# A change to a kernel

A Trainium2 kernel in Tile for eight cores. Each change is traced through the code before it is run; then its result is given, and at the end why.

## The reference

~~~python
import numpy as np
import jax
import jax.numpy as jnp
def _softmax(x, axis=-1):
    return jax.nn.softmax(x, axis=axis)
def _gelu(x):
    return jax.nn.gelu(x, approximate=True)
def _silu(x):
    return jax.nn.silu(x)
def _sigmoid(x):
    return jax.nn.sigmoid(x)
def _layernorm(x, axis=-1, eps=1e-5):
    m = jnp.mean(x, axis=axis, keepdims=True)
    v = jnp.var(x, axis=axis, keepdims=True)
    return (x - m) / jnp.sqrt(v + eps)
def _scatter_add(tgt, idx, src, axis=0):
    return tgt.at[idx].add(src)
def _segment_sum(src, seg, n):
    return jax.ops.segment_sum(src, seg, n)
kernel_name = 'mk_conv_seq_d1_conv_nchw512_a78a9c'
def setup_float32(seed: int = 0):
    np.random.seed(seed)
    _w = jnp.asarray
    def _rec_inputs():
        import jax
        import jax.numpy as jnp
        _gk = jax.random.key(0)
        x = -0.000125 + 0.9999 * jax.random.normal(jax.random.fold_in(_gk, 1), (4, 512, 128, 128), jnp.float32)
        return x
    x = _rec_inputs()
    def _L0_conv_setup():
        import jax, jax.numpy as jnp
        import numpy as np
        B, C, H, W = (4, 512, 128, 128)
        CQ = C // 8
        key = jax.random.key(0)
        ks = jax.random.split(key, 8)
        s = 0.05
        return {'x': jax.random.normal(ks[0], (B, C, H, W), jnp.float32), 'Wq': jax.random.normal(ks[1], (CQ, C), jnp.float32) * s, 'bq': jax.random.normal(ks[2], (CQ,), jnp.float32) * s, 'Wk': jax.random.normal(ks[3], (CQ, C), jnp.float32) * s, 'bk': jax.random.normal(ks[4], (CQ,), jnp.float32) * s, 'Wv': jax.random.normal(ks[5], (C, C), jnp.float32) * s, 'bv': jax.random.normal(ks[6], (C,), jnp.float32) * s, 'gamma': jax.random.uniform(ks[7], (1,), jnp.float32)}
    _L0_conv_all = _L0_conv_setup()
    _L0_conv_in = {k: v for k, v in _L0_conv_all.items() if k in ('Wq', 'bq', 'Wk', 'bk', 'Wv', 'bv', 'gamma', )}
    del _L0_conv_all
    return {
        "x": x,
        "L0_conv_Wq": _L0_conv_in["Wq"],
        "L0_conv_bq": _L0_conv_in["bq"],
        "L0_conv_Wk": _L0_conv_in["Wk"],
        "L0_conv_bk": _L0_conv_in["bk"],
        "L0_conv_Wv": _L0_conv_in["Wv"],
        "L0_conv_bv": _L0_conv_in["bv"],
        "L0_conv_gamma": _L0_conv_in["gamma"],
    }
def reference_float32(x, L0_conv_Wq, L0_conv_bq, L0_conv_Wk, L0_conv_bk, L0_conv_Wv, L0_conv_bv, L0_conv_gamma):
    import jax
    import jax.numpy as jnp
    def _L0_conv_ref(x, Wq, bq, Wk, bk, Wv, bv, gamma):
        import jax, jax.numpy as jnp
        import numpy as np
        B, C, H, W = (4, 512, 128, 128)
        CQ = C // 8
        q = jnp.einsum('oc,bchw->bohw', Wq, x) + bq[None, :, None, None]
        k = jnp.einsum('oc,bchw->bohw', Wk, x) + bk[None, :, None, None]
        v = jnp.einsum('oc,bchw->bohw', Wv, x) + bv[None, :, None, None]
        h = x.shape[2]
        energy_H = jnp.einsum('bchw,bciw->bhwi', q, k)
        diag = jnp.eye(h, dtype=bool)[:, None, :]
        energy_H = jnp.where(diag, -jnp.inf, energy_H)
        energy_W = jnp.einsum('bchw,bchj->bhwj', q, k)
        attn = jax.nn.softmax(jnp.concatenate([energy_H, energy_W], axis=-1), axis=-1)
        attn_H, attn_W = (attn[..., :h], attn[..., h:])
        out = jnp.einsum('bciw,bhwi->bchw', v, attn_H)
        out = out + jnp.einsum('bchj,bhwj->bchw', v, attn_W)
        return gamma[0] * out + x
    def _gn(v, G=32, eps=1e-5):
        B_, C_, H_, W_ = v.shape
        g = v.reshape(B_, G, C_ // G, H_, W_)
        m = jnp.mean(g, axis=(2, 3, 4), keepdims=True)
        s = jnp.var(g, axis=(2, 3, 4), keepdims=True)
        return ((g - m) / jnp.sqrt(s + eps)).reshape(v.shape)
    def _ln_c(v, eps=1e-6):
        m = jnp.mean(v, axis=1, keepdims=True)
        s = jnp.var(v, axis=1, keepdims=True)
        return (v - m) / jnp.sqrt(s + eps)
    def _ln_t(v, eps=1e-5):
        m = jnp.mean(v, axis=-1, keepdims=True)
        s = jnp.var(v, axis=-1, keepdims=True)
        return (v - m) / jnp.sqrt(s + eps)
    def _to_tokens(v):
        B_, C_, H_, W_ = v.shape
        return v.reshape(B_, C_, H_ * W_).transpose(0, 2, 1)
    def _from_tokens(t, like):
        B_, C_, H_, W_ = like.shape
        return t.transpose(0, 2, 1).reshape(B_, C_, H_, W_)
    x = _L0_conv_ref(x, L0_conv_Wq, L0_conv_bq, L0_conv_Wk, L0_conv_bk, L0_conv_Wv, L0_conv_bv, L0_conv_gamma)
    return x
_drawn_inputs = setup_float32
def setup_float32(seed=0):
    import zlib
    import numpy as np
    out = dict(_drawn_inputs(seed))
    spreads = {}
    factors = {}
    for name, (base, spread) in spreads.items():
        noise = np.random.default_rng([zlib.crc32(name.encode()), seed]).standard_normal(out[name].shape)
        drawn = base * np.exp(spread * noise) if base else spread * noise
        out[name] = jnp.asarray(drawn.astype(out[name].dtype))
    for name, factor in factors.items():
        out[name] = (out[name] * factor).astype(out[name].dtype)
    return out
def setup_inputs():
    return {k: jnp.asarray(v).astype(jnp.bfloat16) for k, v in setup_float32(0).items()}
def reference(**inputs):
    out = reference_float32(**{k: v.astype(jnp.float32) for k, v in inputs.items()})
    return jax.tree.map(lambda v: v.astype(jnp.bfloat16), out)
~~~

## The kernel

This version passes the check below.

~~~python
import concourse.bass as bass
from concourse import mybir
from concourse.libnrt import logical_to_physical_core_id, get_dma_mask_from_physical, PhysicalAddress
from concourse.masks import make_identity
BF = mybir.dt.bfloat16
F32 = mybir.dt.float32
ACTF = mybir.ActivationFunctionType
ALU = mybir.AluOpType
AX = mybir.AxisListType
GROUPS = [list(range(8))]
def input_shard_spec():
    return {"x": (None, None, ("core_a", "core_b", "hbm"), None)}
def kernel(tc, ins, outs):
    nc = tc.nc
    x, out = ins["x"], outs[0]
    pid = nc.sync.partition_id()
    P = 128
    def gather(land, z, stream):
        with tc.collective(replica_groups=GROUPS, shared_outs=[land[:]], sems=1,
                           stream=stream, alternate_barrier_sems=True) as cc:
            for arm in tc.SwitchCoreId([mybir.EngineType.Pool], n=256):
                r = arm.logical % 8
                me = arm.pa.phys
                def phys(s):
                    return logical_to_physical_core_id(arm.logical - r + s, arm.node_id_4) % 128
                if r == 0:
                    cc.wait_entry_barrier(synchronizes=[])
                    n = sum(get_dma_mask_from_physical(phys(s), me).bit_count() for s in range(1, 8))
                    cc.wait_inc(cc.sems[0], n, acquire=[land[:]])
                else:
                    pa = PhysicalAddress.from_phys(phys(0))
                    cc.remote_dma(land[:, r - 1], z[:], remote_sem=cc.sems[0], pid=pa.pnc, routing_id=pa.rid,
                                  dma_engine_mask=get_dma_mask_from_physical(me, phys(0)))
    def alltoall(dst, src, pattern, stream="x"):
        with tc.collective(replica_groups=GROUPS, shared_outs=[dst], sems=1, stream=stream) as cc:
            inc = cc.remote_dma_broadcast_einops(dst, src, remote_sem=cc.sems[0], rearrange=pattern)
            cc.wait_inc(cc.sems[0], inc, acquire=[dst])
    with (
        tc.sbuf_pool(name="const", bufs=1) as cp,
        tc.sbuf_pool(name="xp", bufs=2) as xp,
        tc.sbuf_pool(name="vp", bufs=2) as vp,
        tc.sbuf_pool(name="single", bufs=1) as sp,
        tc.sbuf_pool(name="small", bufs=2) as mp,
        tc.sbuf_pool(name="work", bufs=2) as wp,
        tc.sbuf_pool(name="land", bufs=2) as lp,
        tc.psum_pool(name="big", bufs=4) as pb,
        tc.psum_pool(name="pe", bufs=2) as pe,
        tc.psum_pool(name="pt", bufs=2) as pt,
    ):
        xt = {}
        def load_x(b):
            t = xp.tile([P, 4, 2048], BF, name="xs")
            for k in range(4):
                nc.sync.dma_start(out=t[:, k], in_=x[b, k * P:(k + 1) * P].rearrange("p h w -> p (h w)"))
            xt[b] = t
        ident = cp.tile([P, P], BF, name="ident")
        make_identity(nc, ident[:])
        negid = cp.tile([P, P], BF, name="negid")
        nc.vector.tensor_scalar_mul(negid[:], ident[:], -1e30)
        wqkT = cp.tile([P, 4, P], BF, name="wqkT")
        wvT = cp.tile([P, 4, 512], BF, name="wvT")
        bqk = cp.tile([P, 1], F32, name="bqk")
        gam = cp.tile([P, 1], F32, name="gam")
        gbv = cp.tile([P, 4], F32, name="gbv")
        with tc.sbuf_pool(name="wl", bufs=1) as wl:
            wqk = wl.tile([P, 512], BF, name="wqk")
            wv = wl.tile([P, 4, 512], BF, name="wv")
            bqkb = wl.tile([P, 1], BF, name="bqkb")
            gamb = wl.tile([P, 1], BF, name="gamb")
            bvb = wl.tile([P, 4], BF, name="bvb")
            nc.scalar.dma_start(out=wqk[0:64], in_=ins["L0_conv_Wq"][:, :])
            nc.scalar.dma_start(out=wqk[64:128], in_=ins["L0_conv_Wk"][:, :])
            load_x(0)
            nc.scalar.dma_start(out=wv[:], in_=ins["L0_conv_Wv"].rearrange("(m p) c -> p m c", p=P))
            with nc.allow_non_contiguous_dma(reason="small"):
                nc.scalar.dma_start(out=bqkb[0:64], in_=ins["L0_conv_bq"].rearrange("(p o) -> p o", o=1))
                nc.scalar.dma_start(out=bqkb[64:128], in_=ins["L0_conv_bk"].rearrange("(p o) -> p o", o=1))
                nc.scalar.dma_start(out=bvb[:], in_=ins["L0_conv_bv"].rearrange("(m p) -> p m", p=P))
                nc.scalar.dma_start(out=gamb[:], in_=ins["L0_conv_gamma"].rearrange("(p o) -> p o", o=1).broadcast_to([P, 1]))
            nc.vector.tensor_copy(bqk[:], bqkb[:])
            nc.vector.tensor_copy(gam[:], gamb[:])
            nc.vector.tensor_scalar(gbv[:], bvb[:], gam[:], None, op0=ALU.mult)
            tq = pt.tile([P, 4, P], BF, name="tps")
            for k in range(4):
                nc.tensor.transpose(tq[:, k], wqk[:, k * P:(k + 1) * P], ident[:])
            nc.vector.tensor_copy(wqkT[:], tq[:])
            for k in range(4):
                tv = pt.tile([P, 4, P], BF, name="tps")
                for m in range(4):
                    nc.tensor.transpose(tv[:, m], wv[:, m, k * P:(k + 1) * P], ident[:])
                nc.vector.tensor_copy(wvT[:, k].rearrange("p (m c) -> p m c", m=4), tv[:])
        for b in range(4):
            xs = xt[b]
            if b + 1 < 4:
                load_x(b + 1)
            qrow = sp.tile([64, 2048], BF, name="qrow")
            qks = sp.tile([64, 2, 8, 16, 16], BF, name="qks")
            qkc = sp.tile([64, 2, 8, 16, 16], BF, name="qkc")
            for g in range(4):
                ps = pb.tile([P, 512], F32, name="big")
                for k in range(4):
                    nc.tensor.matmul(ps[:], wqkT[:, k], xs[:, k, g * 512:(g + 1) * 512], start=(k == 0), stop=(k == 3))
                nc.vector.tensor_scalar(qrow[:, g * 512:(g + 1) * 512], ps[0:64], bqk[0:64], None, op0=ALU.add)
                for t in range(2):
                    nc.vector.tensor_scalar(
                        qks[:, t, :, :, g * 4:(g + 1) * 4].rearrange("p s w h -> p h s w"),
                        ps[64 * t:64 * t + 64].rearrange("p (h s w) -> p h s w", h=4, s=8),
                        bqk[64 * t:64 * t + 64], None, op0=ALU.add)
            alltoall(qkc[:].rearrange("p t r w h -> p t (r w h)"), qks[:].rearrange("p t r w h -> p t (r w h)"),
                     "R p t (S e) -> S p t (R e)")
            vrow = vp.tile([P, 16, 512], BF, name="vrow")
            for h in range(16):
                ps = pb.tile([P, 512], F32, name="big")
                for k in range(4):
                    nc.tensor.matmul(ps[:], xs[:, k, h * P:(h + 1) * P], wvT[:, k], start=(k == 0), stop=(k == 3))
                nc.scalar.activation(vrow[:, h], ps[:], ACTF.Copy, scale=gam[:])
            vo = sp.tile([P, 16, 516], BF, name="vo")
            alltoall(vo[:, :, 0:512], vrow[:], "R (S w) h c -> S (R h) w c")
            prow = sp.tile([P, 16, P], BF, name="prow")
            nmw = mp.tile([P, 16], F32, name="nmw")
            lw = mp.tile([P, 16], F32, name="lw")
            for g in range(4):
                e = pe.tile([P, 4, P], F32, name="e")
                for i in range(4):
                    h = 4 * g + i
                    kr = qks[:, 1, :, :, h].rearrange("p s w -> p (s w)")
                    nc.tensor.matmul(e[:, i], qrow[:, h * P:(h + 1) * P], kr, start=True, stop=True)
                nc.vector.tensor_reduce(nmw[:, 4 * g:4 * g + 4], e[:], axis=AX.X, op=ALU.max, negate=True)
                for i in range(4):
                    h = 4 * g + i
                    nc.scalar.activation(prow[:, h], e[:, i], ACTF.Exp, bias=nmw[:, h:h + 1], accum_out=lw[:, h:h + 1])
            nc.vector.memset(vo[:, :, 515:516], 0.0)
            lh = mp.tile([P, 16], F32, name="lh")
            for g in range(4):
                qcg = wp.tile([64, 4, 8, 16], BF, name="qcg")
                nc.vector.tensor_copy(qcg[:], qkc[:, 0, :, 4 * g:4 * g + 4, :].rearrange("p r w h -> p w r h"))
                e = pe.tile([P, 4, P], F32, name="e")
                nc.tensor.matmul(e[:], negid[:], ident[:].unsqueeze(1).broadcast_to([P, 4, P]), start=True, stop=False)
                for i in range(4):
                    w = 4 * g + i
                    nc.tensor.matmul(e[:, i], qcg[:, i].rearrange("p r h -> p (r h)"), qkc[:, 1, :, w, :], start=False, stop=(i == 3))
                nc.vector.tensor_reduce(vo[:, 4 * g:4 * g + 4, 512], e[:], axis=AX.X, op=ALU.max, negate=True)
                pc = wp.tile([P, 4, P], BF, name="pc")
                for i in range(4):
                    w = 4 * g + i
                    nc.scalar.activation(pc[:, i], e[:, i], ACTF.Exp, bias=vo[:, w, 512:513], accum_out=lh[:, w:w + 1])
                tp = pt.tile([P, 4, P], BF, name="tps")
                for i in range(4):
                    nc.tensor.transpose(tp[:, i], pc[:, i], ident[:])
                pct = wp.tile([P, 4, P], BF, name="pct")
                nc.vector.tensor_copy(pct[:], tp[:])
                for i in range(4):
                    w = 4 * g + i
                    ps = pb.tile([P, 512], F32, name="big")
                    nc.tensor.matmul(ps[:], pct[:, i], vo[:, w, 0:512], start=True, stop=True)
                    if i % 2:
                        nc.scalar.copy(vo[:, w, 0:512], ps[:])
                    else:
                        nc.vector.tensor_copy(vo[:, w, 0:512], ps[:])
            nc.vector.tensor_copy(vo[:, :, 513], lh[:])
            nc.vector.tensor_tensor(vo[:, :, 514], lh[:], vo[:, :, 513], op=ALU.subtract)
            ohr = sp.tile([P, 16, 516], BF, name="ohr")
            alltoall(ohr[:], vo[:], "R (S h) w c -> S (R w) h c")
            nmr = ohr[:, :, 512]
            lhr = mp.tile([P, 16], F32, name="lhr")
            nc.vector.tensor_tensor(lhr[:], ohr[:, :, 513], ohr[:, :, 514], op=ALU.add)
            nm = mp.tile([P, 16], F32, name="nm")
            ab = mp.tile([P, 2, 16], F32, name="ab")
            den = mp.tile([P, 2, 16], F32, name="den")
            rl = mp.tile([P, 16], F32, name="rl")
            nc.vector.tensor_tensor(nm[:], nmr, nmw[:], op=ALU.min)
            nc.vector.tensor_tensor(ab[:, 0], nm[:], nmr, op=ALU.subtract)
            nc.vector.tensor_tensor(ab[:, 1], nm[:], nmw[:], op=ALU.subtract)
            nc.scalar.activation(ab[:], ab[:], ACTF.Exp)
            nc.vector.tensor_tensor(den[:, 0], ab[:, 0], lhr[:], op=ALU.mult)
            nc.vector.tensor_tensor(den[:, 1], ab[:, 1], lw[:], op=ALU.mult)
            nc.vector.tensor_tensor(rl[:], den[:, 0], den[:, 1], op=ALU.add)
            nc.vector.reciprocal(rl[:], rl[:])
            nc.vector.tensor_tensor(ab[:], ab[:], rl[:].unsqueeze(1).broadcast_to([P, 2, 16]), op=ALU.mult)
            for g in range(4):
                dg = wp.tile([P, 4, P], BF, name="dg")
                tp = pt.tile([P, 4, P], BF, name="tps")
                for i in range(4):
                    h = 4 * g + i
                    nc.vector.tensor_scalar(dg[:, i], ident[:], ab[:, 0, h:h + 1], None, op0=ALU.mult)
                    nc.vector.tensor_scalar(prow[:, h], prow[:, h], ab[:, 1, h:h + 1], None, op0=ALU.mult)
                    nc.tensor.transpose(tp[:, i], prow[:, h], ident[:])
                pwt = wp.tile([P, 4, P], BF, name="pwt")
                nc.scalar.copy(pwt[:], tp[:])
                z = wp.tile([P, 4, 512], BF, name="z")
                for m in range(4):
                    ps = pb.tile([P, 512], F32, name="big")
                    for i in range(4):
                        h = 4 * g + i
                        nc.tensor.matmul(ps[:, i * P:(i + 1) * P], vrow[:, h, m * P:(m + 1) * P], pwt[:, i], start=True, stop=False)
                        nc.tensor.matmul(ps[:, i * P:(i + 1) * P], ohr[:, h, m * P:(m + 1) * P], dg[:, i], start=False, stop=True)
                    nc.vector.scalar_tensor_tensor(z[:, m], ps[:], gbv[:, m:m + 1], xs[:, m, g * 512:(g + 1) * 512], op0=ALU.add, op1=ALU.add)
                land = lp.tile([P, 7, 4, 512], BF, name="land")
                gather(land, z, f"z{g % 2}")
                for r in range(8):
                    ov = out[b].rearrange("(k p) h w -> p k (h w)", p=P)
                    src = z[:] if r == 0 else land[:, r - 1]
                    nc.sync.dma_start(out=ov[:, :, r * 2048 + g * 512:r * 2048 + (g + 1) * 512], in_=src,
                                      cond=(pid == 0), cond_hint=True)
~~~

## The check

Each version is built for the chip and then run in the instruction-level simulator with its race detector on. The run must end, and the outputs must be finite and agree with the reference within bounds. A version can fail by a data race, a semaphore race, a deadlock, NaN or inf, wrong values, a read of memory that it has not written, or a refusal by the build. The simulator fills memory that was never written with NaN and refuses most reads of bytes that still belong to an earlier tile. Tile gives a tile its slot at its first write; tiles of one tag take their slots in the order in which the code first writes them, while other ready work may be reordered; a deadlock over slots is found when the kernel is built.

## Change 1, to the kernel above

~~~diff
--- before.py
+++ after.py
@@ -1,4 +1,3 @@
-import concourse.bass as bass
 from concourse import mybir
 from concourse.libnrt import logical_to_physical_core_id, get_dma_mask_from_physical, PhysicalAddress
 from concourse.masks import make_identity
@@ -8,15 +7,15 @@
 ALU = mybir.AluOpType
 AX = mybir.AxisListType
 GROUPS = [list(range(8))]
+P = 128
 def input_shard_spec():
     return {"x": (None, None, ("core_a", "core_b", "hbm"), None)}
 def kernel(tc, ins, outs):
     nc = tc.nc
     x, out = ins["x"], outs[0]
     pid = nc.sync.partition_id()
-    P = 128
     def gather(land, z, stream):
-        with tc.collective(replica_groups=GROUPS, shared_outs=[land[:]], sems=1,
+        with tc.collective(replica_groups=GROUPS, shared_outs=[land], sems=1,
                            stream=stream, alternate_barrier_sems=True) as cc:
             for arm in tc.SwitchCoreId([mybir.EngineType.Pool], n=256):
                 r = arm.logical % 8
@@ -26,19 +25,22 @@
                 if r == 0:
                     cc.wait_entry_barrier(synchronizes=[])
                     n = sum(get_dma_mask_from_physical(phys(s), me).bit_count() for s in range(1, 8))
-                    cc.wait_inc(cc.sems[0], n, acquire=[land[:]])
+                    cc.wait_inc(cc.sems[0], n, acquire=[land])
                 else:
                     pa = PhysicalAddress.from_phys(phys(0))
-                    cc.remote_dma(land[:, r - 1], z[:], remote_sem=cc.sems[0], pid=pa.pnc, routing_id=pa.rid,
+                    cc.remote_dma(land[:, r - 1], z, remote_sem=cc.sems[0], pid=pa.pnc, routing_id=pa.rid,
                                   dma_engine_mask=get_dma_mask_from_physical(me, phys(0)))
-    def alltoall(dst, src, pattern, stream="x"):
-        with tc.collective(replica_groups=GROUPS, shared_outs=[dst], sems=1, stream=stream) as cc:
-            inc = cc.remote_dma_broadcast_einops(dst, src, remote_sem=cc.sems[0], rearrange=pattern)
-            cc.wait_inc(cc.sems[0], inc, acquire=[dst])
+    def alltoall(*moves):
+        with tc.collective(replica_groups=GROUPS, shared_outs=[m[0] for m in moves], sems=len(moves), stream="x") as cc:
+            incs = [cc.remote_dma_broadcast_einops(d, s, remote_sem=cc.sems[i], rearrange=pat)
+                    for i, (d, s, pat) in enumerate(moves)]
+            for i, (d, s, pat) in enumerate(moves):
+                cc.wait_inc(cc.sems[i], incs[i], acquire=[d])
     with (
         tc.sbuf_pool(name="const", bufs=1) as cp,
-        tc.sbuf_pool(name="xp", bufs=2) as xp,
-        tc.sbuf_pool(name="vp", bufs=2) as vp,
+        tc.sbuf_pool(name="xp", bufs=3) as xp,
+        tc.sbuf_pool(name="vp", bufs=3) as vp,
+        tc.sbuf_pool(name="dbl", bufs=2) as dp,
         tc.sbuf_pool(name="single", bufs=1) as sp,
         tc.sbuf_pool(name="small", bufs=2) as mp,
         tc.sbuf_pool(name="work", bufs=2) as wp,
@@ -47,75 +49,118 @@
         tc.psum_pool(name="pe", bufs=2) as pe,
         tc.psum_pool(name="pt", bufs=2) as pt,
     ):
-        xt = {}
-        def load_x(b):
-            t = xp.tile([P, 4, 2048], BF, name="xs")
-            for k in range(4):
-                nc.sync.dma_start(out=t[:, k], in_=x[b, k * P:(k + 1) * P].rearrange("p h w -> p (h w)"))
-            xt[b] = t
+        xt, vt, vot, oht, pr, pctt = {}, {}, {}, {}, {}, {}
+        qkt = sp.tile([P, 2, 8, 16, 16], BF, name="qkt")
+        qks, qkc = qkt[0:64], qkt[64:128]
         ident = cp.tile([P, P], BF, name="ident")
-        make_identity(nc, ident[:])
         negid = cp.tile([P, P], BF, name="negid")
-        nc.vector.tensor_scalar_mul(negid[:], ident[:], -1e30)
         wqkT = cp.tile([P, 4, P], BF, name="wqkT")
         wvT = cp.tile([P, 4, 512], BF, name="wvT")
         bqk = cp.tile([P, 1], F32, name="bqk")
         gam = cp.tile([P, 1], F32, name="gam")
         gbv = cp.tile([P, 4], F32, name="gbv")
-        with tc.sbuf_pool(name="wl", bufs=1) as wl:
-            wqk = wl.tile([P, 512], BF, name="wqk")
-            wv = wl.tile([P, 4, 512], BF, name="wv")
-            bqkb = wl.tile([P, 1], BF, name="bqkb")
-            gamb = wl.tile([P, 1], BF, name="gamb")
-            bvb = wl.tile([P, 4], BF, name="bvb")
-            nc.scalar.dma_start(out=wqk[0:64], in_=ins["L0_conv_Wq"][:, :])
-            nc.scalar.dma_start(out=wqk[64:128], in_=ins["L0_conv_Wk"][:, :])
-            load_x(0)
-            nc.scalar.dma_start(out=wv[:], in_=ins["L0_conv_Wv"].rearrange("(m p) c -> p m c", p=P))
-            with nc.allow_non_contiguous_dma(reason="small"):
-                nc.scalar.dma_start(out=bqkb[0:64], in_=ins["L0_conv_bq"].rearrange("(p o) -> p o", o=1))
-                nc.scalar.dma_start(out=bqkb[64:128], in_=ins["L0_conv_bk"].rearrange("(p o) -> p o", o=1))
-                nc.scalar.dma_start(out=bvb[:], in_=ins["L0_conv_bv"].rearrange("(m p) -> p m", p=P))
-                nc.scalar.dma_start(out=gamb[:], in_=ins["L0_conv_gamma"].rearrange("(p o) -> p o", o=1).broadcast_to([P, 1]))
-            nc.vector.tensor_copy(bqk[:], bqkb[:])
-            nc.vector.tensor_copy(gam[:], gamb[:])
-            nc.vector.tensor_scalar(gbv[:], bvb[:], gam[:], None, op0=ALU.mult)
-            tq = pt.tile([P, 4, P], BF, name="tps")
-            for k in range(4):
-                nc.tensor.transpose(tq[:, k], wqk[:, k * P:(k + 1) * P], ident[:])
-            nc.vector.tensor_copy(wqkT[:], tq[:])
-            for k in range(4):
-                tv = pt.tile([P, 4, P], BF, name="tps")
-                for m in range(4):
-                    nc.tensor.transpose(tv[:, m], wv[:, m, k * P:(k + 1) * P], ident[:])
-                nc.vector.tensor_copy(wvT[:, k].rearrange("p (m c) -> p m c", m=4), tv[:])
-        for b in range(4):
+        bqkb = cp.tile([P, 1], BF, name="bqkb")
+        gamb = cp.tile([P, 1], BF, name="gamb")
+        bvb = cp.tile([P, 4], BF, name="bvb")
+        def load_x(b):
+            t = xp.tile([P, 2, 4, 1024], BF, name="xs")
+            for G in range(2):
+                for k in range(0, 4, 2):
+                    nc.sync.dma_start(out=t[:, G, k:k + 2], in_=x[b, k * P:(k + 2) * P, 8 * G:8 * G + 8].rearrange("(k p) h w -> p k (h w)", p=P))
+            xt[b] = t
+        sa = vp.tile([P, 16, 256], BF, name="vrow")
+        sb = vp.tile([P, 16, 256], BF, name="vrow")
+        wqk = sb[:, 0:2].rearrange("p a c -> p (a c)")
+        wv = sa[:].rearrange("p (m a) c -> p m (a c)", m=4)[:, :, 0:512]
+        nc.scalar.dma_start(out=wqk[0:64], in_=ins["L0_conv_Wq"][:, :])
+        nc.scalar.dma_start(out=wqk[64:128], in_=ins["L0_conv_Wk"][:, :])
+        load_x(0)
+        nc.scalar.dma_start(out=wv, in_=ins["L0_conv_Wv"].rearrange("(m p) c -> p m c", p=P))
+        with nc.allow_non_contiguous_dma(reason="small"):
+            nc.scalar.dma_start(out=bqkb[0:64], in_=ins["L0_conv_bq"].rearrange("(p o) -> p o", o=1))
+            nc.scalar.dma_start(out=bqkb[64:128], in_=ins["L0_conv_bk"].rearrange("(p o) -> p o", o=1))
+            nc.scalar.dma_start(out=bvb[:], in_=ins["L0_conv_bv"].rearrange("(m p) -> p m", p=P))
+            nc.scalar.dma_start(out=gamb[:], in_=ins["L0_conv_gamma"].rearrange("(p o) -> p o", o=1).broadcast_to([P, 1]))
+        make_identity(nc, ident[:])
+        nc.vector.tensor_scalar_mul(negid[:], ident[:], -1e30)
+        nc.vector.tensor_copy(bqk[:], bqkb[:])
+        nc.vector.tensor_copy(gam[:], gamb[:])
+        nc.vector.tensor_scalar(gbv[:], bvb[:], gam[:], None, op0=ALU.mult)
+        tq = pt.tile([P, 4, P], BF, name="tps")
+        for k in range(4):
+            nc.tensor.transpose(tq[:, k], wqk[:, k * P:(k + 1) * P], ident[:])
+        nc.vector.tensor_copy(wqkT[:], tq[:])
+        for k in range(4):
+            tv = pt.tile([P, 4, P], BF, name="tps")
+            for m in range(4):
+                nc.tensor.transpose(tv[:, m], wv[:, m, k * P:(k + 1) * P], ident[:])
+            nc.vector.tensor_copy(wvT[:, k].rearrange("p (m c) -> p m c", m=4), tv[:])
+        def qk_proj(b):
             xs = xt[b]
-            if b + 1 < 4:
-                load_x(b + 1)
             qrow = sp.tile([64, 2048], BF, name="qrow")
-            qks = sp.tile([64, 2, 8, 16, 16], BF, name="qks")
-            qkc = sp.tile([64, 2, 8, 16, 16], BF, name="qkc")
             for g in range(4):
                 ps = pb.tile([P, 512], F32, name="big")
                 for k in range(4):
-                    nc.tensor.matmul(ps[:], wqkT[:, k], xs[:, k, g * 512:(g + 1) * 512], start=(k == 0), stop=(k == 3))
-                nc.vector.tensor_scalar(qrow[:, g * 512:(g + 1) * 512], ps[0:64], bqk[0:64], None, op0=ALU.add)
+                    nc.tensor.matmul(ps[:], wqkT[:, k], xs[:, g // 2, k, (g % 2) * 512:(g % 2) * 512 + 512], start=(k == 0), stop=(k == 3))
+                nc.scalar.activation(qrow[:, g * 512:(g + 1) * 512], ps[0:64], ACTF.Identity, bias=bqk[0:64])
                 for t in range(2):
                     nc.vector.tensor_scalar(
                         qks[:, t, :, :, g * 4:(g + 1) * 4].rearrange("p s w h -> p h s w"),
                         ps[64 * t:64 * t + 64].rearrange("p (h s w) -> p h s w", h=4, s=8),
                         bqk[64 * t:64 * t + 64], None, op0=ALU.add)
-            alltoall(qkc[:].rearrange("p t r w h -> p t (r w h)"), qks[:].rearrange("p t r w h -> p t (r w h)"),
-                     "R p t (S e) -> S p t (R e)")
-            vrow = vp.tile([P, 16, 512], BF, name="vrow")
-            for h in range(16):
-                ps = pb.tile([P, 512], F32, name="big")
-                for k in range(4):
-                    nc.tensor.matmul(ps[:], xs[:, k, h * P:(h + 1) * P], wvT[:, k], start=(k == 0), stop=(k == 3))
-                nc.scalar.activation(vrow[:, h], ps[:], ACTF.Copy, scale=gam[:])
-            vo = sp.tile([P, 16, 516], BF, name="vo")
-            alltoall(vo[:, :, 0:512], vrow[:], "R (S w) h c -> S (R h) w c")
+            pr[b] = [qrow]
+        def v_proj(u):
+            b, f = u // 2, u % 2
+            xs = xt[b]
+            vt[u] = vp.tile([P, 16, 256], BF, name="vrow")
+            for h2 in range(8):
+                ps = pb.tile([P, 2, 256], F32, name="big")
+                for i in range(2):
+                    h = 2 * h2 + i
+                    for k in range(4):
+                        nc.tensor.matmul(ps[:, i], xs[:, h // 8, k, (h % 8) * P:(h % 8 + 1) * P], wvT[:, k, 256 * f:256 * f + 256],
+                                         start=(k == 0), stop=(k == 3))
+                nc.scalar.activation(vt[u][:, 2 * h2:2 * h2 + 2], ps[:], ACTF.Copy, scale=gam[:])
+        def mv_qk():
+            return (qkc.rearrange("p t r w h -> p t (r w h)"), qks.rearrange("p t r w h -> p t (r w h)"),
+                    "R p t (S e) -> S p t (R e)")
+        def mv_v(u):
+            vot[u] = dp.tile([P, 16, 256], BF, name="vo")
+            return (vot[u][:], vt[u][:], "R (S w) h c -> S (R h) w c")
+        def mv_o(u):
+            oht[u] = dp.tile([P, 16, 256], BF, name="ohr")
+            return (oht[u][:], vot[u][:], "R (S h) w c -> S (R w) h c")
+        def mv_st(b):
+            sr = mp.tile([P, 16, 4], BF, name="sr")
+            pr[b].append(sr)
+            return (sr[:], pr[b][2][:], "R (S h) w c -> S (R w) h c")
+        def col_weights(b):
+            pct = sp.tile([P, 16, P], BF, name="pct")
+            sc = mp.tile([P, 16, 4], BF, name="sc")
+            lh = mp.tile([P, 16], F32, name="lh")
+            nc.vector.memset(sc[:, :, 3:4], 0.0)
+            for g in range(4):
+                qcg = wp.tile([P, 4, 8, 16], BF, name="qcg")[64:128]
+                nc.vector.tensor_copy(qcg, qkc[:, 0, :, 4 * g:4 * g + 4, :].rearrange("p r w h -> p w r h"))
+                e = pe.tile([P, 4, P], F32, name="e")
+                nc.tensor.matmul(e[:], negid[:], ident[:].unsqueeze(1).broadcast_to([P, 4, P]), start=True, stop=False)
+                for i in range(4):
+                    w = 4 * g + i
+                    nc.tensor.matmul(e[:, i], qcg[:, i].rearrange("p r h -> p (r h)"), qkc[:, 1, :, w, :], start=False, stop=(i == 3))
+                nc.vector.tensor_reduce(sc[:, 4 * g:4 * g + 4, 0], e[:], axis=AX.X, op=ALU.max, negate=True)
+                pc = wp.tile([P, 4, P], BF, name="pc")
+                for i in range(4):
+                    w = 4 * g + i
+                    nc.scalar.activation(pc[:, i], e[:, i], ACTF.Exp, bias=sc[:, w, 0:1], accum_out=lh[:, w:w + 1])
+                tp = pt.tile([P, 4, P], BF, name="tps")
+                for i in range(4):
+                    nc.tensor.transpose(tp[:, i], pc[:, i], ident[:])
+                nc.scalar.copy(pct[:, 4 * g:4 * g + 4], tp[:])
+            nc.vector.tensor_copy(sc[:, :, 1], lh[:])
+            nc.vector.tensor_tensor(sc[:, :, 2], lh[:], sc[:, :, 1], op=ALU.subtract)
+            pr[b] += [pct, sc]
+        def row_weights(b):
+            qrow = pr[b][0]
             prow = sp.tile([P, 16, P], BF, name="prow")
             nmw = mp.tile([P, 16], F32, name="nmw")
             lw = mp.tile([P, 16], F32, name="lw")
@@ -129,45 +174,27 @@
                 for i in range(4):
                     h = 4 * g + i
                     nc.scalar.activation(prow[:, h], e[:, i], ACTF.Exp, bias=nmw[:, h:h + 1], accum_out=lw[:, h:h + 1])
-            nc.vector.memset(vo[:, :, 515:516], 0.0)
-            lh = mp.tile([P, 16], F32, name="lh")
-            for g in range(4):
-                qcg = wp.tile([64, 4, 8, 16], BF, name="qcg")
-                nc.vector.tensor_copy(qcg[:], qkc[:, 0, :, 4 * g:4 * g + 4, :].rearrange("p r w h -> p w r h"))
-                e = pe.tile([P, 4, P], F32, name="e")
-                nc.tensor.matmul(e[:], negid[:], ident[:].unsqueeze(1).broadcast_to([P, 4, P]), start=True, stop=False)
-                for i in range(4):
-                    w = 4 * g + i
-                    nc.tensor.matmul(e[:, i], qcg[:, i].rearrange("p r h -> p (r h)"), qkc[:, 1, :, w, :], start=False, stop=(i == 3))
-                nc.vector.tensor_reduce(vo[:, 4 * g:4 * g + 4, 512], e[:], axis=AX.X, op=ALU.max, negate=True)
-                pc = wp.tile([P, 4, P], BF, name="pc")
-                for i in range(4):
-                    w = 4 * g + i
-                    nc.scalar.activation(pc[:, i], e[:, i], ACTF.Exp, bias=vo[:, w, 512:513], accum_out=lh[:, w:w + 1])
-                tp = pt.tile([P, 4, P], BF, name="tps")
-                for i in range(4):
-                    nc.tensor.transpose(tp[:, i], pc[:, i], ident[:])
-                pct = wp.tile([P, 4, P], BF, name="pct")
-                nc.vector.tensor_copy(pct[:], tp[:])
-                for i in range(4):
-                    w = 4 * g + i
-                    ps = pb.tile([P, 512], F32, name="big")
-                    nc.tensor.matmul(ps[:], pct[:, i], vo[:, w, 0:512], start=True, stop=True)
-                    if i % 2:
-                        nc.scalar.copy(vo[:, w, 0:512], ps[:])
-                    else:
-                        nc.vector.tensor_copy(vo[:, w, 0:512], ps[:])
-            nc.vector.tensor_copy(vo[:, :, 513], lh[:])
-            nc.vector.tensor_tensor(vo[:, :, 514], lh[:], vo[:, :, 513], op=ALU.subtract)
-            ohr = sp.tile([P, 16, 516], BF, name="ohr")
-            alltoall(ohr[:], vo[:], "R (S h) w c -> S (R w) h c")
-            nmr = ohr[:, :, 512]
+            pr[b] += [prow, nmw, lw]
+        def column(u):
+            pct, vo = pctt.get(u // 2) or pr[u // 2][1], vot[u]
+            for w2 in range(8):
+                ps = pb.tile([P, 2, 256], F32, name="big")
+                for i in range(2):
+                    w = 2 * w2 + i
+                    nc.tensor.matmul(ps[:, i], pct[:, w], vo[:, w], start=True, stop=True)
+                if w2 % 4 != 3:
+                    nc.scalar.copy(vo[:, 2 * w2:2 * w2 + 2], ps[:])
+                else:
+                    nc.vector.tensor_copy(vo[:, 2 * w2:2 * w2 + 2], ps[:])
+        def combine(b):
+            _, _, _, sr, prow, nmw, lw = pr[b]
             lhr = mp.tile([P, 16], F32, name="lhr")
-            nc.vector.tensor_tensor(lhr[:], ohr[:, :, 513], ohr[:, :, 514], op=ALU.add)
             nm = mp.tile([P, 16], F32, name="nm")
             ab = mp.tile([P, 2, 16], F32, name="ab")
             den = mp.tile([P, 2, 16], F32, name="den")
             rl = mp.tile([P, 16], F32, name="rl")
+            nmr = sr[:, :, 0]
+            nc.vector.tensor_tensor(lhr[:], sr[:, :, 1], sr[:, :, 2], op=ALU.add)
             nc.vector.tensor_tensor(nm[:], nmr, nmw[:], op=ALU.min)
             nc.vector.tensor_tensor(ab[:, 0], nm[:], nmr, op=ALU.subtract)
             nc.vector.tensor_tensor(ab[:, 1], nm[:], nmw[:], op=ALU.subtract)
@@ -177,28 +204,73 @@
             nc.vector.tensor_tensor(rl[:], den[:, 0], den[:, 1], op=ALU.add)
             nc.vector.reciprocal(rl[:], rl[:])
             nc.vector.tensor_tensor(ab[:], ab[:], rl[:].unsqueeze(1).broadcast_to([P, 2, 16]), op=ALU.mult)
-            for g in range(4):
-                dg = wp.tile([P, 4, P], BF, name="dg")
+            dg = sp.tile([P, 16, P], BF, name="dg")
+            pwt = sp.tile([P, 16, P], BF, name="pwt")
+            for g in range(4):
                 tp = pt.tile([P, 4, P], BF, name="tps")
                 for i in range(4):
                     h = 4 * g + i
-                    nc.vector.tensor_scalar(dg[:, i], ident[:], ab[:, 0, h:h + 1], None, op0=ALU.mult)
                     nc.vector.tensor_scalar(prow[:, h], prow[:, h], ab[:, 1, h:h + 1], None, op0=ALU.mult)
+                    nc.vector.tensor_scalar(dg[:, h], ident[:], ab[:, 0, h:h + 1], None, op0=ALU.mult)
                     nc.tensor.transpose(tp[:, i], prow[:, h], ident[:])
-                pwt = wp.tile([P, 4, P], BF, name="pwt")
-                nc.scalar.copy(pwt[:], tp[:])
-                z = wp.tile([P, 4, 512], BF, name="z")
-                for m in range(4):
+                nc.scalar.copy(pwt[:, 4 * g:4 * g + 4], tp[:])
+            pctt[b] = pr[b][1]
+            pr[b] = (dg, pwt)
+        def final(u, G):
+            b, f = u // 2, u % 2
+            ohr, xs, vrow = oht[u], xt[b], vt[u]
+            dg, pwt = pr[b]
+            for g in (2 * G, 2 * G + 1):
+                for m in range(2):
                     ps = pb.tile([P, 512], F32, name="big")
                     for i in range(4):
                         h = 4 * g + i
-                        nc.tensor.matmul(ps[:, i * P:(i + 1) * P], vrow[:, h, m * P:(m + 1) * P], pwt[:, i], start=True, stop=False)
-                        nc.tensor.matmul(ps[:, i * P:(i + 1) * P], ohr[:, h, m * P:(m + 1) * P], dg[:, i], start=False, stop=True)
-                    nc.vector.scalar_tensor_tensor(z[:, m], ps[:], gbv[:, m:m + 1], xs[:, m, g * 512:(g + 1) * 512], op0=ALU.add, op1=ALU.add)
-                land = lp.tile([P, 7, 4, 512], BF, name="land")
-                gather(land, z, f"z{g % 2}")
-                for r in range(8):
-                    ov = out[b].rearrange("(k p) h w -> p k (h w)", p=P)
-                    src = z[:] if r == 0 else land[:, r - 1]
-                    nc.sync.dma_start(out=ov[:, :, r * 2048 + g * 512:r * 2048 + (g + 1) * 512], in_=src,
-                                      cond=(pid == 0), cond_hint=True)
+                        nc.tensor.matmul(ps[:, i * P:(i + 1) * P], vrow[:, h, m * P:(m + 1) * P], pwt[:, h], start=True, stop=False)
+                        nc.tensor.matmul(ps[:, i * P:(i + 1) * P], ohr[:, h, m * P:(m + 1) * P], dg[:, h], start=False, stop=True)
+                    k = 2 * f + m
+                    xv = xs[:, G, k, (g % 2) * 512:(g % 2) * 512 + 512]
+                    nc.vector.scalar_tensor_tensor(xv, ps[:], gbv[:, k:k + 1], xv, op0=ALU.add, op1=ALU.add)
+        def emit(u, G):
+            b, f = u // 2, u % 2
+            zs = xt[b][:, G, 2 * f:2 * f + 2]
+            land = lp.tile([P, 7, 2, 1024], BF, name="land")
+            gather(land[:], zs, f"z{G}")
+            ov = out[b, 256 * f:256 * f + 256].rearrange("(k p) h w -> p k (h w)", p=P)
+            for r in range(8):
+                o = r * 2048 + G * 1024
+                nc.sync.dma_start(out=ov[:, :, o:o + 1024], in_=zs if r == 0 else land[:, r - 1], cond=(pid == 0), cond_hint=True)
+        qk_proj(0)
+        alltoall(mv_qk())
+        load_x(1)
+        v_proj(0)
+        alltoall(mv_v(0))
+        load_x(2)
+        v_proj(1)
+        col_weights(0)
+        alltoall(mv_v(1), mv_st(0))
+        row_weights(0)
+        column(0)
+        alltoall(mv_o(0))
+        for u in range(8):
+            b, f = u // 2, u % 2
+            if u + 2 < 8:
+                if f == 0:
+                    qk_proj(b + 1)
+                    v_proj(u + 2)
+                    alltoall(mv_qk(), mv_v(u + 2))
+                else:
+                    v_proj(u + 2)
+                    col_weights(b + 1)
+                    alltoall(mv_v(u + 2), mv_st(b + 1))
+                    row_weights(b + 1)
+            if f == 0:
+                combine(b)
+            final(u, 0)
+            emit(u, 0)
+            final(u, 1)
+            if u + 1 < 8:
+                column(u + 1)
+                alltoall(mv_o(u + 1))
+            emit(u, 1)
+            if u == 1:
+                load_x(3)
~~~

### Trace

1. Hunks in order.
- `import concourse.bass` goes; `P` becomes a module name; `gather` takes access patterns in place of tiles.
- `alltoall(*moves)` runs several moves in one collective on stream "x", with `sems=len(moves)`.
- Pools: `xp` and `vp` go to 3 slots; a new `dbl` pool with 2 slots holds `vo` and `ohr`.
- `qks` and `qkc` become partitions 0-63 and 64-127 of one `qkt`. Weights are staged in two `vrow` tiles. `xs` is [P,2,4,1024].
- `qk_proj` biases `qrow` on ScalarE. V is split into two channel halves, with u = 2b+f.
- Column statistics move from columns 512-515 of `vo` to `sc`/`sr`. `qcg` sits on partitions 64-127.
- `pct`, `dg` and `pwt` hold all 16 rows or columns. `z` is written in place into `xs`. The batch loop becomes a pipeline over u = 0..7.

2. Is a removed name still used? No printed line uses `bass.`. `gather(land[:], zs, ...)` indexes `land[:, r - 1]` as [P,2,1024], the shape of `zs`. The names agree.

3. Space per partition, in KiB: `xs` 3×16=48, `vrow` 3×8=24, `vo` and `ohr` 2×8 each=32. `single` is `qkt` 8 plus `qrow`, `pct`, `prow`, `dg`, `pwt` at 4 each=28. `work` is 4, `land` 2×28=56, const about 5.6, small about 2. The sum is near 200, against about 208 usable. PSUM stays at 4+2+2=8 banks. It fits.

4. Weight staging: could `v_proj` overwrite weights too early? `wqk` is `sb[:, 0:2]` flattened, 512 elements. `wv` is rows of 4×256=1024 elements cut to 512, four of them. First writes of tag `vrow` are sb, sa, vt0, vt1, vt2. vt0 gets the third slot; vt1 and vt2 need sb and sa, whose last readers are the transposes into `wqkT` and `wvT`, issued earlier in the code. No cycle, and no read after the overwrite.

5. `vrow` later on: at trip u, `v_proj(u + 2)` needs the slot of vt[u-1], last read by `final(u-1, 1)` in the previous trip. At u=5, vt7 takes vt4's slot; `final(4,1)` is already in the code. Closed by the position of `final`.

6. `vo` and `ohr`: `mv_v(u + 2)` takes vot[u]'s slot, last read by `mv_o(u)`. For u=0 that is in the prologue; for u=3 it is at the end of trip 2. `mv_o(u + 1)` takes oht[u-1]'s slot, read last by `final(u-1, 1)`. Each release precedes its need.

7. Does the in-place `xv` destroy an input still needed? `final` writes `xs[:, G, k, ...]` with k=2f+m. `qk_proj(b)` runs in trip 2b-2, `v_proj(2b)` in 2b-2, `v_proj(2b+1)` in 2b-1; all precede `final(2b, 0)`. For b=0 all three are in the prologue. At f=0 only k=0,1 change, so the residual for f=1 (k=2,3) is intact. `final(u,1)` writes G=1 while `emit(u,0)` may still be reading G=0: disjoint. `load_x(3)` stands after `emit(1,1)`, reuses batch 0's slot and is first needed by `qk_proj(3)` in trip 4. How the gather's source read is counted for release is not shown by the printed lines.

8. Index check of the new x layout: g=3 reads `xs[:, 1, k, 512:1024]`, rows 12-15; h=9 reads G=1, offset 128. `load_x` with G=1 loads rows 8-15. The output offset `r * 2048 + G * 1024` covers two g values. Consistent.

9. The `pr` list: `[qrow]`, then `+= [pct, sc]`, then `mv_st` appends `sr` and sends `pr[b][2]`, which is `sc`; then `[prow, nmw, lw]`. `combine` unpacks seven items with `sr` fourth. It then replaces `pr[b]` by `(dg, pwt)`, so `column(1)` in trip 0 must use `pctt[0]`, set in `combine(0)`. `column(2)` in trip 1 uses `pr[1][1]`, set by `col_weights(1)` in that same trip. The `or` needs a tile to be truthy, which no printed line contradicts.

10. One-slot tiles: `pct` of b+1 is written in trip 2b+1, after `column(2b+1)` in trip 2b. `prow` of b+1 in trip 2b+1 follows `combine(b)`. `dg`/`pwt` of b+1 in trip 2b+2 follow `final(2b+1,1)`. `qrow` of b+1 in trip 2b follows `row_weights(b)`. Every predecessor's last reader comes earlier in the code.

11. `qkt`: `qk_proj(b+1)` rewrites `qks` after `row_weights(b)`, and the exchange rewrites `qkc` after `col_weights(b)`. All bytes of `qkc` arrive before `col_weights`: `acquire=[d]`. Only `qcg[64:128]` is written and read, so its unwritten lower half is never consumed.

12. Operands in `col_weights`: both matmul inputs start at partition 64 with 64 rows, a legal start in the Trainium skill's TensorE page (0/32/64/96). But the bank `e` is opened by a 128-row matmul and continued by a row tile at 64. Do different row tiles collide? The PSUM page states the collision for different row tiles of one tiling mode. Here the four followers share one row tile, and the opener spans all rows, including 64-127, so it overlaps them rather than being disjoint. Matmuls also start and complete in program order. `row_weights` uses rows 0-63 but its own `e` tile, in another bank while both live. No collision is shown, though this is the least certain access.

13. Accumulation flags: in `v_proj`, `ps[:, i]` finishes its four k steps before i=1 opens the bank with start; only bits are cleared, so i=0 data stay. `column` has single-step groups. In `final` each (i) pair completes before the next start. In `e`, one start covers 512 columns and the followers add. Sums are right.

14. ScalarE and VectorE both read `ps` in `qk_proj`, one bank, quadrants 0-1. Without ordering that would be a collision; same-bank pairs of two engines within a tensor are serialised by Tile. `bqk[0:64]` is a legal per-partition bias.

15. Statistics: `sc[:, :, 3:4]` is zeroed, 0 by the reduce, 1 and 2 from `lh`, so all 4 are written before `mv_st`. `sr` receives all of [P,16,4]: 8 cores × 16 w. Runs are 8 bytes, slow yet whole. `lhr` adds columns 1 and 2, as intended.

16. Semaphores: with two moves, `sems[0]` and `sems[1]` each get their own `inc` and wait, so neither wait counts the other's increments. All cores issue the same sequence of x, z0 and z1 collectives. z0 and z1 each occur once per u with `alternate_barrier_sems`. How barriers and semaphores are recycled on stream "x" with 1 or 2 sems is not shown by the printed lines.

17. Weighing: no fault was followed to an end. The riskiest new access is the row-64 matmul into `e` behind the full-height opener, closed by the overlapping rows and in-order matmuls; next is the two-semaphore collective, closed by `cc.wait_inc(cc.sems[i], incs[i], acquire=[d])`. The forecast is that the version should pass, with a PSUM conflict or a collective-semaphore fault as the residual risks.

Verdict before the run: it passes the check (chance of passing: 77 in 100).

### Result

The version passed the check.

## Why change 1 passed

A near version gave wrong values:

~~~text
AssertionError: relative error 2.405962e-01 > 2e-2
assert 0.24059617525751395 < 0.02
~~~

From that version to this one:

~~~diff
--- before.py
+++ after.py
@@ -50,5 +50,5 @@
         tc.psum_pool(name="pt", bufs=2) as pt,
     ):
-        xt, vt, vot, oht, pr = {}, {}, {}, {}, {}
+        xt, vt, vot, oht, pr, pctt = {}, {}, {}, {}, {}, {}
         qkt = sp.tile([P, 2, 8, 16, 16], BF, name="qkt")
         qks, qkc = qkt[0:64], qkt[64:128]
@@ -177,5 +177,5 @@
             pr[b] += [prow, nmw, lw]
         def column(u):
-            pct, vo = pr[u // 2][1], vot[u]
+            pct, vo = pctt.get(u // 2) or pr[u // 2][1], vot[u]
             for w2 in range(8):
                 ps = pb.tile([P, 2, 256], F32, name="big")
@@ -215,4 +215,5 @@
                     nc.tensor.transpose(tp[:, i], prow[:, h], ident[:])
                 nc.scalar.copy(pwt[:, 4 * g:4 * g + 4], tp[:])
+            pctt[b] = pr[b][1]
             pr[b] = (dg, pwt)
         def final(u, G):
~~~

The place where this could most easily break is `column(u)`, which fetches its weights by position. For odd u, `column(2b+1)` is called in trip u = 2b, after `combine(b)` has run in that same trip. `combine(b)` ends with `pr[b] = (dg, pwt)`, so from then on `pr[b][1]` is `pwt`, not `pct`. Two lines keep the right tile: `pctt[b] = pr[b][1]`, placed before the rebinding, and `pctt.get(u // 2) or pr[u // 2][1]` in `column`. For even u, `combine` has not yet run for that batch, so `pr[b][1]` is still `pct`.

The near version lacks exactly these lines. There `column(1)`, `column(3)`, `column(5)` and `column(7)` multiply by `pwt`, the scaled and transposed row weights. `pct` and `pwt` are both `[P, 16, P]` in BF and both fully written, so nothing is refused and the numbers stay finite. The f = 1 half of the column term, channels 256 to 511 of every batch, is therefore wrong, which fits `relative error 2.405962e-01 > 2e-2`. The deciding rule comes from the code: a Python name is read when the call is traced, and Tile orders accesses to whichever tile it is handed. The older kernel used each local `pct` within its own g loop, with no list between.

The trace in hindsight. Step 9 decided it: it saw that `combine` replaces `pr[b]` by `(dg, pwt)` and that `column(1)` in trip 0 "must use `pctt[0]`", which the near version's run confirms. Step 17 ranked other accesses as riskiest and did not name this one. Step 9's truthiness of a tile was a guess; the build and the correct values settle it here. Steps 7 and 16 left open the gather's source release and semaphore recycling; the pass shows no fault there in the simulator. Step 12's opener over all rows followed by row-64 matmuls raised nothing in the simulator, but its behaviour on a chip is not run.

To carry over. When a loop is pipelined and tiles are kept in a Python list that a later stage rebinds, list each positional read against the rebinding in trace order; a same-shaped tile at that index gives finite wrong values without a build error.
